# A change to a kernel

A Trainium2 kernel in raw Bass. Each change is traced through the code before it is run; then its result is given, and at the end why.

## The inputs

From the reference program:

~~~python
kernel_name = 'mk_prb_d1_jaxref_r4_80b870'
_drawn_inputs = setup_inputs
def setup_inputs(seed: int=0):
    np.random.seed(seed)
    _w = jnp.asarray
    def _L0_attn_setup():
        import jax, jax.numpy as jnp
        import numpy as np
        HEADS = 32
        key = jax.random.key(seed)
        ks = jax.random.split(key, 5)
        H = 1024
        B, S = (2, 512)
        w_scale = 1.0 / np.sqrt(H)
        return {'x': jax.random.normal(ks[0], (B, S, H), dtype=jnp.float32), 'attn_qkvw': jax.random.normal(ks[1], (H, 3 * H), dtype=jnp.float32) * w_scale, 'attn_qkvb': jax.random.normal(ks[2], (3 * H,), dtype=jnp.float32) * 0.02, 'attn_ow': jax.random.normal(ks[3], (H, H), dtype=jnp.float32) * w_scale, 'attn_ob': jax.random.normal(ks[4], (H,), dtype=jnp.float32) * 0.02}
    _L0_attn_in = _L0_attn_setup()
    def _L0_ffn_setup():
        import jax, jax.numpy as jnp
        import numpy as np
        IN_F = 1024
        OUT_F = 1024
        RANK = 8
        NUM_EXPERTS = 64
        TOP_K = 16
        ROUTER_DIM = 16
        ALPHA = 32
        SCALING = ALPHA / TOP_K
        BOTTLENECK = NUM_EXPERTS * RANK
        key = jax.random.key(seed)
        ks = jax.random.split(key, 5)
        x = jax.random.normal(ks[0], (4, 1024, IN_F), dtype=jnp.float32)
        bound_a = float(np.sqrt(6.0 / IN_F))
        A_w = jax.random.uniform(ks[1], (BOTTLENECK, IN_F), jnp.float32, -bound_a, bound_a)
        B_w = jax.random.normal(ks[2], (OUT_F, BOTTLENECK), dtype=jnp.float32) * 0.02
        Wq_w = jax.random.normal(ks[3], (ROUTER_DIM, IN_F), dtype=jnp.float32) * 0.02
        keys = jax.random.normal(ks[4], (NUM_EXPERTS, ROUTER_DIM), dtype=jnp.float32) * 0.01
        return {'x': x, 'A_w': A_w, 'B_w': B_w, 'Wq_w': Wq_w, 'keys': keys}
    _L0_ffn_in = _L0_ffn_setup()
    _d = {'L0_attn_x': _L0_attn_in['x'], 'L0_attn_attn_qkvw': _L0_attn_in['attn_qkvw'], 'L0_attn_attn_qkvb': _L0_attn_in['attn_qkvb'], 'L0_attn_attn_ow': _L0_attn_in['attn_ow'], 'L0_attn_attn_ob': _L0_attn_in['attn_ob'], 'L0_ffn_A_w': _L0_ffn_in['A_w'], 'L0_ffn_B_w': _L0_ffn_in['B_w'], 'L0_ffn_Wq_w': _L0_ffn_in['Wq_w'], 'L0_ffn_keys': _L0_ffn_in['keys']}
    _x0 = _d['L0_attn_x']
    _d['L0_attn_x'] = jax.random.normal(jax.random.fold_in(jax.random.key(seed), 1), (1, 2048, 1024), dtype=_x0.dtype)
    del _x0
    return _d
def setup_inputs(seed=0):
    import zlib
    import numpy as np
    out = dict(_drawn_inputs(seed))
    spreads = {}
    factors = {'L0_attn_attn_qkvb': 2.833, 'L0_attn_attn_ob': 2.885}
    for name, (base, spread) in spreads.items():
        noise = np.random.default_rng([zlib.crc32(name.encode()), seed]).standard_normal(out[name].shape)
        drawn = base * np.exp(spread * noise) if base else spread * noise
        out[name] = jnp.asarray(drawn.astype(out[name].dtype))
    for name, factor in factors.items():
        out[name] = (out[name] * factor).astype(out[name].dtype)
    return out
~~~

## The kernel

This version passes the check below. Parts that the changes do not touch are left out, as marked.

~~~python
from contextlib import ExitStack
import concourse.bass as bass
from concourse import mybir
F32 = mybir.dt.float32
F32R = mybir.dt.float32r
ALU = mybir.AluOpType
ACT = mybir.ActivationFunctionType
AX_X = mybir.AxisListType.X
P = 128
T = 2048
D = 1024
HEADS = 32
HD = D // HEADS
SCALE = HD ** -0.5
EPS = 1e-5
KT = D // P
TT = T // P
NQ = 512
QB = T // NQ
CHUNK = NQ // P
EXPERTS = 64
RANK = 8
BOTTLENECK = EXPERTS * RANK
ROUTER = 16
SCALING = 2.0
LOWEST = -3.0e38
ROUTER_BLOCK = 0
QK_BLOCKS = 2 * D // P
V_BLOCKS = D // P
Z_BLOCKS = BOTTLENECK // P
V0 = 1 + QK_BLOCKS
Z0 = V0 + V_BLOCKS
# ... lines 33 to 45 stand in the diff
    if isinstance(value, int) and value <= 0:
        return
    eng.wait_ge(sem, value)
def project_inputs(nc, x, wcat, keys_t, qk_scr, v_scr, gate_scr, cz_scr):
    with ExitStack() as ctx:
        def sb(name, shape, dt=F32):
            return ctx.enter_context(nc.sbuf_tensor(name, shape, dt))
        def sem(name):
            return ctx.enter_context(nc.semaphore(name))
        xhi = sb("xhi", [P, KT, T], F32R)
        xlo = sb("xlo", [P, KT, T], F32R)
        wraw = sb("wraw", [P, 2, WROW])
        whi = sb("whi", [P, 2, KT * P], F32R)
        wlo = sb("wlo", [P, 2, KT * P], F32R)
        ehi = sb("ehi", [P, 2, T])
        elo = sb("elo", [P, 2, T])
        stage = sb("stage", [P, 2 * T])
        ident = sb("ident", [P, P])
# ... lines 64 to 67 left out
        top = sb("top", [P, TT, 16])
        gsum = sb("gsum", [P, TT, 2])
        ps = ctx.enter_context(nc.psum_tensor("ps_a", [P, 8, NQ], F32))
        ps_flat = ps[:, :, :].rearrange("p b n -> p (b n)")
# ... lines 72 to 74 left out
        sc_flat = stage[:, T:T + TT * EXPERTS]
        sc = sc_flat.rearrange("p (t e) -> p t e", e=EXPERTS)
        left_flat = stage[:, T + TT * EXPERTS:T + 2 * TT * EXPERTS]
        left = left_flat.rearrange("p (t e) -> p t e", e=EXPERTS)
        gate_t = stage[0:EXPERTS, 0:T]
# ... lines 80 to 112 left out
        def product(blk, nb):
            return 2 * nb + blk + 1 if isinstance(blk, int) and blk < 2 else quarter(blk, nb)
        def hi_count(blk, nb):
            return 4 * blk + nb - 3
        def transposed(t):
            u = t % 2
            return ps[:, 4 + 2 * u:6 + 2 * u, :].rearrange("p b (k n) -> p (b k) n", n=P)
# ... lines 120 to 123 left out
        def _(sp):
            def load_w(blk, slot):
                sp.dma_start(wraw[:, slot, :], wcat[bass.ds(blk, 1), :, :].rearrange("a p n -> (a p) n")) \
                    .then_inc(w_loaded[slot], 16)
# ... lines 128 to 131 left out
            def store_qk(blk, u):
                row = (blk - 1) * P
                for part, ev in ((0, ehi), (1, elo)):
                    sp.dma_start(qk_scr[part, bass.ds(row, P), :], ev[:, u, :]).then_inc(stored[u], 16)
# ... lines 136 to 140 left out
            with sp.Fori(1, QB) as c:
                for t in range(CHUNK):
                    sp.wait_ge(xn_ready, CHUNK * c + t - CHUNK + 1)
                    sp.dma_start(x_in[:, t, :], x[bass.ds((CHUNK * c + t) * P, P), :]).then_inc(x_loaded[t], 16)
# ... lines 145 to 168 left out
            for b in range(Z_BLOCKS):
                blk, u = Z0 + b, b % 2
                sp.wait_ge(lo_done, quarter(blk, 3))
                for half in range(2):
                    c = slice(half * T // 2, (half + 1) * T // 2)
                    sp.dma_start(cz_scr[D + b * P:D + (b + 1) * P, c], elo[:, u, c]).then_inc(stored[u], 16)
# ... lines 175 to 180 left out
        def _(pool):
            pool.memset(ident[:, :], 0.0).then_inc(ident_done, 1)
# ... lines 183 to 194 left out
        def _(pe):
            pe.wait_ge(ident_done, 2)
            def transpose_x(c, half):
                for t in (2 * half, 2 * half + 1):
                    n = CHUNK * c + t
                    pe.wait_ge(xn_ready, n + 1)
                    wait(pe, xlo_done, n - 1)
                    for k in range(KT):
                        last = pe.transpose(ps[:, 4 + 2 * (t % 2) + k // 4, (k % 4) * P:(k % 4 + 1) * P],
                                            xn[:, t, k * P:(k + 1) * P], ident[:, :])
                    last.then_inc(xt_ready, 1)
            def project(slot, nb):
                n = 0
                tk = bass.ds(nb * NQ, NQ)
                for k in range(KT):
                    wk = slice(k * P, (k + 1) * P)
                    for w, xx in ((whi, xhi), (whi, xlo), (wlo, xhi)):
                        last = pe.matmul(ps_flat[:, tk], w[:, slot, wk], xx[:, k, tk],
                                         start=(n == 0), stop=(n == 3 * KT - 1))
                        n += 1
                last.then_inc(mm_ready, 1)
            def qk_block(u, blk):
                pe.wait_ge(wlo_done, blk + 1)
                for nb in range(QB):
                    wait(pe, lo_done, quarter(blk - 1, nb))
# ... lines 220 to 238 left out
            for t in range(TT):
                last = pe.matmul(ps[:, 6 + t // 8, (t % 8) * EXPERTS:(t % 8 + 1) * EXPERTS],
                                 qr_t[:, t * P:(t + 1) * P], keys[:, :], start=True, stop=True)
            last.then_inc(score_ready, 1)
            qk_block(1, 2)
            pe.wait_ge(gate_ready, 1)
            for t in range(TT):
                last = pe.transpose(ps[0:EXPERTS, 4 + t // 4, (t % 4) * P:(t % 4 + 1) * P], sc[:, t, :], ident[:, :])
            last.then_inc(gtr_ready, 1)
# ... lines 248 to 251 left out
            def transpose_v(u, blk, nb):
                pe.wait_ge(hi_done, hi_count(blk, nb))
                pe.wait_ge(lo_done, quarter(blk, nb) - 2)
                for t in range(4):
                    c = slice(nb * NQ + t * P, nb * NQ + (t + 1) * P)
                    last = pe.transpose(ps[:, 4 + nb % 2, t * P:(t + 1) * P], ehi[:, u, c], ident[:, :])
                last.then_inc(vtr_ready, 1)
# ... lines 259 to 271 left out
        def _(act):
            def round_w(blk, slot, loads):
                act.wait_ge(w_loaded[slot], 16 * loads)
                wait(act, mm_ready, product(blk - 2, 3) if not isinstance(blk, int) or blk >= 2 else 0)
                act.activation(whi[:, slot, :], wraw[:, slot, 0:KT * P], ACT.Copy).then_inc(whi_done, 1)
# ... lines 277 to 302 left out
            def part(i, rounded):
# ... lines 304 to 324 left out
        def _(dve):
            def normalise(c, half):
                for t in (2 * half, 2 * half + 1):
                    n = CHUNK * c + t
                    dve.wait_ge(x_loaded[t], 16 * (c + 1))
                    for part in range(2):
                        dve.bn_stats(stats[:, t, part, :], x_in[:, t, part * 512:(part + 1) * 512]) \
                            .then_inc(stats_done, 1)
                    dve.wait_ge(stats_done, 2 * n + 2)
                    dve.sem_inc(stats_seen, 1)
                    dve.bn_aggr(mv[:, t, :], stats[:, t, :, :]).then_inc(mean_done, 1)
                    dve.wait_ge(mean_done, n + 1)
                    dve.tensor_scalar(mv[:, t, 1:2], mv[:, t, 1:2], EPS, None, ALU.add).then_inc(var_ready, 1)
                for t in (2 * half, 2 * half + 1):
                    n = CHUNK * c + t
                    dve.wait_ge(std_ready, n + 1)
                    dve.reciprocal(std[:, t, 1:2], std[:, t, 0:1]).then_inc(rstd_done, 1)
                    dve.wait_ge(rstd_done, n + 1)
                    wait(dve, xt_ready, n - CHUNK + 1)
                    dve.tensor_scalar(xn[:, t, :], x_in[:, t, :], mv[:, t, 0:1], std[:, t, 1:2],
                                      ALU.subtract, ALU.mult).then_inc(xn_ready, 1)
# ... lines 346 to 359 left out
            with dve.Fori(1, QB) as c:
                normalise(c, 0)
                rest_x(c - 1, 1)
                normalise(c, 1)
                rest_x(c, 0)
                router_query(c - 1)
            rest_x(QB - 1, 1)
            router_query(QB - 1)
            def rest(u, blk):
                for nb in range(QB):
                    c = slice(nb * NQ, (nb + 1) * NQ)
                    dve.wait_ge(hi_done, hi_count(blk, nb))
                    dve.scalar_tensor_tensor(out=elo[:, u, c].bitcast(F32R), in0=ps[:, nb, :],
                                             scalar=wraw[:, (u + 1) % 2, KT * P:WROW], in1=ehi[:, u, c],
                                             op0=ALU.add, op1=ALU.subtract).then_inc(lo_done, 1)
# ... lines 375 to 379 left out
            def before():
                dve.wait_ge(top_step, steps[0])
            dve.wait_ge(score_ready, 1)
            done(dve.tensor_copy(sc_flat, ps[:, 6:8, :].rearrange("p b n -> p (b n)")))
            before()
            for t in range(TT):
                done(dve.max(top[:, t, 0:8], sc[:, t, :]))
            before()
            for t in range(TT):
                done(dve.match_replace(left[:, t, :], top[:, t, 0:8], sc[:, t, :], LOWEST))
            before()
            for t in range(TT):
                done(dve.max(top[:, t, 8:16], left[:, t, :]))
            before()
            for t in range(TT):
                done(dve.match_replace(left[:, t, :], top[:, t, 8:16], left[:, t, :], LOWEST))
            before()
            done(dve.tensor_tensor(left_flat, left_flat, sc_flat, ALU.not_equal))
            before()
            dve.tensor_tensor(sc, sc, top[:, :, 0:1].broadcast_to([P, TT, EXPERTS]), ALU.subtract) \
                .then_inc(shifted_ready, 1)
            dve.wait_ge(gexp_ready, 1)
            done(dve.tensor_tensor(sc_flat, sc_flat, left_flat, ALU.mult))
            before()
            done(dve.tensor_reduce(gsum[:, :, 0:1], sc, AX_X, ALU.add))
            before()
            done(dve.reciprocal(gsum[:, :, 1:2], gsum[:, :, 0:1]))
            before()
            done(dve.tensor_scalar(gsum[:, :, 0:1], gsum[:, :, 1:2], SCALING, None, ALU.mult))
            before()
            dve.tensor_tensor(sc, sc, gsum[:, :, 0:1].broadcast_to([P, TT, EXPERTS]), ALU.mult) \
# ... lines 411 to 413 left out
            dve.tensor_copy(gate_t, ps[0:EXPERTS, 4:8, :].rearrange("p b n -> p (b n)")).then_inc(gate_t_ready, 1)
            with dve.Fori(1, QK_BLOCKS // 2) as i:
# ... lines 416 to 418 left out
            with dve.Fori(QK_BLOCKS // 2, (QK_BLOCKS + V_BLOCKS) // 2) as i:
                for u, blk in pair(i):
                    dve.wait_ge(stored[u], 32 * i)
                    for nb in range(QB):
                        dve.wait_ge(vtr_ready, quarter(blk - V0, nb))
                        dve.tensor_copy(elo[:, u, nb * NQ:(nb + 1) * NQ], ps[:, 4 + nb % 2, :]).then_inc(lo_done, 1)
            for b in range(Z_BLOCKS):
                blk, u = Z0 + b, b % 2
                dve.wait_ge(stored[u], 32 * ((blk - 1) // 2))
                dve.wait_ge(gates_loaded[u], 16 * RANK * (b // 2 + 1))
                for nb in range(QB):
                    c = slice(nb * NQ, (nb + 1) * NQ)
                    dve.wait_ge(mm_ready, quarter(blk, nb))
                    dve.tensor_tensor(elo[:, u, c], ps[:, nb, :], gates[:, u, c], ALU.mult).then_inc(lo_done, 1)
def attend(nc, qk_scr, v_scr, recip_scr, cz_scr, w2, w_early, early_loaded):
    with ExitStack() as ctx:
        def sb(name, shape, dt=F32):
            return ctx.enter_context(nc.sbuf_tensor(name, shape, dt))
        def sem(name):
            return ctx.enter_context(nc.semaphore(name))
        kp = [sb(f"kp{s}", [P, T], F32R) for s in range(SLOTS)]
        qp = [sb(f"qp{s}", [P, T], F32R) for s in range(SLOTS)]
# ... lines 441 to 446 stand in the diff
        sums_q = sb("sums_q", [P, T // P])
        recip_q = sb("recip_q", [P, T // P])
# ... lines 449 to 460 stand in the diff
        v_loaded = [sem(f"v_loaded{s}") for s in range(SLOTS)]
        negmax_loaded = [sem(f"negmax_loaded{s}") for s in range(SLOTS)]
        st_ready = sem("st_ready")
# ... lines 464 to 472 stand in the diff
        sums_spread = sem("sums_spread")
        recip_done = sem("recip_done")
        recip_stored = sem("recip_stored")
# ... lines 476 to 535 stand in the diff
                        .then_inc(sums_spread, 16)
                sp.wait_ge(recip_done, h + 1)
                sp.dma_start(recip_scr.rearrange("(p c) -> p c", p=P), recip_q[:, :]).then_inc(recip_stored, 16)
                sp.wait_ge(recip_stored, 16 * (h + 1))
# ... lines 540 to 567 stand in the diff
        def _(pool):
            pool.memset(ident[:, :], 0.0).then_inc(ident_done, 1)
            pool.wait_ge(ident_done, 1)
            pool.affine_select(out=ident[:, :], in_=ident[:, :], compare_op=ALU.not_equal, fill=1.0,
                               base=0, pattern=[[-1, P]], channel_multiplier=1).then_inc(ident_done, 1)
            pool.memset(ones[:, :], 1.0).then_inc(ones_done, 1)
            for s in range(SLOTS):
# ... lines 575 to 768 stand in the diff
            return ctx.enter_context(nc.sbuf_tensor(name, shape, dt))
        def sem(name):
            return ctx.enter_context(nc.semaphore(name))
        whi = sb("w2hi", [P, OUT_KT, D], F32R)
        wlo = sb("w2lo", [P, OUT_KT, D], F32R)
        w_late = sb("w2_late", [P, OUT_KT - EARLY, D])
        craw = sb("craw", [P, 2, OUT_KT, P])
        chi = sb("chi", [P, 2, OUT_KT, P], F32R)
        clo = sb("clo", [P, 2, OUT_KT, P], F32R)
        xt = sb("xt", [P, 2, D])
        ob = sb("ob", [P, D])
        res = sb("res", [P, 2, D])
        ps = ctx.enter_context(nc.psum_tensor("ps_c", [P, 8, NQ], F32))
        w_loaded = [sem(f"w2_loaded{k}") for k in range(EARLY, OUT_KT)]
# ... lines 783 to 798 left out
        def _(sp):
            def load(i, u):
                tok = bass.ds((2 * i + u) * P, P)
                sp.dma_start(craw[:, u, :, :], cz_scr[:, tok].rearrange("(k p) t -> p k t", p=P)) \
                    .then_inc(c_loaded[u], 16)
                sp.dma_start(xt[:, u, :], x[tok, :]).then_inc(x_loaded[u], 16)
            load(0, 0)
# ... lines 806 to 808 left out
            load(0, 1)
            with sp.Fori(0, TT // 2 - 1) as i:
                for u in range(2):
# ... lines 812 to 814 left out
                    load(i + 1, u)
                    sp.dma_start(out[bass.ds((2 * i + u) * P, P), :], res[:, u, :]).then_inc(out_stored[u], 16)
            for u in range(2):
                n = TT - 1 + u
                sp.wait_ge(res_ready, n)
                sp.dma_start(out[(n - 1) * P:n * P, :], res[:, u, :]).then_inc(out_stored[u], 16)
            for u in range(2):
                sp.wait_ge(out_stored[u], 16 * TT // 2)
        @block.gpsimd
        def _(pool):
            pool.wait_ge(ob_loaded, 16)
            with pool.Fori(0, TT // 2) as i:
                for u in range(2):
                    pool.wait_ge(x_loaded[u], 16 * (i + 1))
                    pool.tensor_tensor(xt[:, u, :], xt[:, u, :], ob[:, :], ALU.add).then_inc(xb_done, 1)
        @block.tensor
        def _(pe):
            def tile(i, u, first=False):
                pe.wait_ge(chi_done, 2 * i + u + 1)
                pe.wait_ge(clo_done, 2 * i + u + 1)
                wait(pe, res_ready, 2 * i + u - 1)
                n = 0
                for k in range(OUT_KT):
                    if first:
                        pe.wait_ge(whi_done, k + 1)
                        pe.wait_ge(wlo_done, k + 1)
                    for c, w in ((chi, whi), (chi, wlo), (clo, whi)):
                        for b in range(2):
                            last = pe.matmul(ps[:, 2 * u + b, :], c[:, u, k, :], w[:, k, b * NQ:(b + 1) * NQ],
                                             start=(n == 0), stop=(n == 3 * OUT_KT - 1))
                        n += 1
                last.then_inc(mm_ready, 1)
            tile(0, 0, True)
            tile(0, 1)
            with pe.Fori(1, TT // 2) as i:
# ... lines 850 to 852 left out
        def _(act):
            def split(i, u):
                act.wait_ge(c_loaded[u], 16 * (i + 1))
                wait(act, mm_ready, 2 * i + u - 1)
                act.activation(chi[:, u, :, :], craw[:, u, :, :], ACT.Copy).then_inc(chi_done, 1)
            def split_w(k):
                act.wait_ge(early_loaded if k < EARLY else w_loaded[k - EARLY], 16)
                act.activation(whi[:, k, :], raw_w(k), ACT.Copy).then_inc(whi_done, 1)
# ... lines 861 to 870 left out
        def _(dve):
# ... lines 872 to 879 left out
            def finish(i, u):
                dve.wait_ge(mm_ready, 2 * i + u + 1)
                dve.wait_ge(xb_done, 2 * i + u + 1)
                wait(dve, out_stored[u], 16 * i)
                dve.tensor_tensor(res[:, u, :], ps[:, 2 * u:2 * u + 2, :].rearrange("p b n -> p (b n)"),
                                  xt[:, u, :], ALU.add).then_inc(res_ready, 1)
# ... lines 886 to 900 left out
def build(nc, x, wcat, keys_t, w2, bias, out):
    qk_scr = nc.dram_tensor("qk_scr", [2, 2 * D, T], F32, kind="Internal").ap()
    v_scr = nc.dram_tensor("v_scr", [V_BLOCKS, P, T], F32, kind="Internal").ap()
    gate_scr = nc.dram_tensor("gate_scr", [EXPERTS, T], F32, kind="Internal").ap()
    recip_scr = nc.dram_tensor("recip_scr", [T], F32, kind="Internal").ap()
    cz_scr = nc.dram_tensor("cz_scr", [D + BOTTLENECK, T], F32, kind="Internal").ap()
# ... lines 907 to 938 left out
~~~

## The check

Each version is built for the chip and then run in the instruction-level simulator with its race detector on. The run must end, and the outputs must be finite and agree with the reference within bounds. A version can fail by a data race, a semaphore race, a deadlock, NaN or inf, wrong values, a read of memory that it has not written, or a refusal by the build. The simulator fills memory that was never written with NaN and refuses most reads of bytes that still belong to an earlier tile.

## Change 1, to the kernel above

~~~diff
--- before.py
+++ after.py
@@ -33,13 +33,17 @@
 BLOCKS = Z0 + Z_BLOCKS
 WROW = KT * P + 1
 PACK = 3 * HD
-POOL_TILES = [0, 1, 2, 3, 4, 6, 7, 8, 9, 11, 12, 14]
+BASE_TILE = 0
+CHAIN_TILES = [2, 5, 8, 11, 14]
+POOL_TILES = [1, 3, 4, 6, 7, 9, 10, 12, 13, 15]
 LAST_POOL_TILES = [0, 1, 2, 3, 4, 6, 8, 10]
-POOL_OPS = len(POOL_TILES) - 1
-LEAD = 3
-POOL_SUMS_AT, TAKE_SUMS_AT, RECIPROCAL_AT, NORMALISE_AT = 3, 4, 8, 10
+LAST_ONES_TILES = [5, 7, 9, 11, 12, 13, 14, 15]
+LAST = HEADS - 1
+SLOTS = 3
 RING = 8
-SLOTS = 4
+LEAD = 4
+TRANSPOSED_AT = TT - LEAD + 1
+SUMS_AT, TAKE_SUMS_AT, RECIPROCAL_AT, NORMALISE_AT = 4, 5, 9, 10
 OUT_KT = KT + Z_BLOCKS
 EARLY = 6
 def wait(eng, sem, value):
@@ -441,6 +445,7 @@
         vh = [sb(f"vh{s}", [P, TT, HD]) for s in range(SLOTS)]
         probs = [sb(f"probs{s}", [P, T]) for s in range(RING)]
         psum_p = [sb(f"psum_p{s}", [P, T]) for s in range(2)]
+        psum_q = [sb(f"psum_q{s}", [P, T]) for s in range(2)]
         raw_ctx = [sb(f"raw_ctx{s}", [P, NQ]) for s in range(2)]
         out_ctx = [sb(f"out_ctx{s}", [P, NQ]) for s in range(2)]
         sums_b = sb("sums_b", [P, NQ])
@@ -449,12 +454,12 @@
         recip_b = sb("recip_b", [P, NQ])
         part_max = [sb(f"part_max{s}", [P, TT, QB]) for s in range(2)]
         row_max = [sb(f"row_max{s}", [P, TT]) for s in range(2)]
-        neg_max = [sb(f"neg_max{s}", [TT, P]) for s in range(SLOTS)]
+        neg_max = [sb(f"neg_max{s}", [TT, P]) for s in range(2)]
         ones = sb("ones", [P, HD])
         ident = sb("ident_b", [P, P])
         ps = ctx.enter_context(nc.psum_tensor("ps_b", [P, 8, NQ], F32))
-        ST_BANKS, MAX_BANKS = 2, 4
-        MAX_BANK, PV_BANK, SUM_BANK = 2, 6, 7
+        ST_BANKS, RING_BANKS = 3, 4
+        RING_BANK, PV_BANK = 3, 7
         ident_done = sem("b_ident_done")
         ones_done = sem("ones_done")
         kq_loaded = [sem(f"kq_loaded{s}") for s in range(SLOTS)]
@@ -464,9 +469,12 @@
         exp_done = sem("exp_done")
         pv_done = sem("pv_done")
         pool_done = sem("pool_done")
+        cleared = sem("cleared")
+        chained = sem("chained")
         mx_ready = sem("mx_ready")
         mx_free = sem("mx_free")
         rowmax_ready = sem("rowmax_ready")
+        neg_ready = sem("neg_ready")
         raw_done = sem("raw_done")
         sum_ready = sem("sum_ready")
         sums_taken = sem("sums_taken")
@@ -476,60 +484,82 @@
         recip_loaded = sem("recip_loaded")
         ctx_ready = sem("ctx_ready")
         ctx_stored = [sem("ctx_stored0"), sem("ctx_stored1")]
-        TRANSPOSED_AT = TT - LEAD
-        UNITS = QB * TT + 1
-        LAST = (HEADS // SLOTS - 1, SLOTS - 1)
-        def head(g, j, ahead=0):
-            return g + (j + ahead) // SLOTS, (j + ahead) % SLOTS
-        def number(g, j):
-            return SLOTS * g + j
-        def is_last(g, j):
-            return isinstance(g, int) and (g, j) == LAST
-        def st_bank(g, j, b):
-            return b % (QB if is_last(g, j) else ST_BANKS)
-        def target(g, j, t):
-            return (*head(g, j, 1 if t + LEAD < TT else 2), (t + LEAD) % TT)
-        def has_maxima(g, j, t):
-            return not isinstance(g, int) or number(*target(g, j, t)[:2]) < HEADS
-        def unit(g, j, t, b):
-            r = QB * (TT + LEAD) + 1 + QB * t + b + (1 if t > TRANSPOSED_AT else 0)
-            return SLOTS * UNITS * g + UNITS * j + r, (UNITS * j + r) % MAX_BANKS
-        def transposed_unit(g, j):
-            return unit(g, j, TRANSPOSED_AT, QB if has_maxima(g, j, TRANSPOSED_AT) else 0)
-        def tiles(g, j):
-            by_pool = LAST_POOL_TILES if is_last(g, j) else POOL_TILES
-            return by_pool, [t for t in range(TT) if t not in by_pool]
-        def pool_count(g, j, t):
-            return POOL_OPS * number(g, j) + max(1, tiles(g, j)[0].index(t))
-        def scheduled(engine, body):
-            body(-1, SLOTS - 1, False, False)
-            for j in range(SLOTS):
-                body(0, j, True, j > 0)
-            with engine.Fori(1, LAST[0]) as g:
-                for j in range(SLOTS):
-                    body(g, j, True, True)
-            for j in range(SLOTS):
-                body(LAST[0], j, True, True)
+        def target(h, t):
+            return (h + 1, t + LEAD) if t + LEAD < TT else (h + 2, t + LEAD - TT)
+        def has_maxima(h, t):
+            return target(h, t)[0] < HEADS
+        def first_step(h):
+            return 0 if h >= 0 else -LEAD
+        ring_order = []
+        for h in range(-1, HEADS):
+            for t in range(first_step(h), TT):
+                if has_maxima(h, t):
+                    ring_order += [("max", h, t, b) for b in range(QB)]
+                if t == SUMS_AT and h >= 1:
+                    ring_order.append(("sum", h - 1, 0, 0))
+                if t == TRANSPOSED_AT and h < LAST:
+                    ring_order.append(("flip", h + 1, 0, 0))
+        ring_order.append(("sum", LAST, 0, 0))
+        ring_place = {u: n for n, u in enumerate(ring_order)}
+        maxima_until = [0]
+        for u in ring_order:
+            maxima_until.append(maxima_until[-1] + (u[0] == "max"))
+        def ring_bank(u):
+            return RING_BANK + ring_place[u] % RING_BANKS
+        def maxima_count(u):
+            return maxima_until[ring_place[u] + 1]
+        def wait_ring(eng, u):
+            n = ring_place[u] - RING_BANKS
+            if n < 0:
+                return
+            kind, h = ring_order[n][:2]
+            if kind == "max":
+                eng.wait_ge(mx_free, maxima_until[n + 1])
+            elif kind == "sum":
+                eng.wait_ge(sums_taken, h + 1)
+            else:
+                eng.wait_ge(neg_ready, h + 1)
+        def pool_tiles(h):
+            return LAST_POOL_TILES if h == LAST else POOL_TILES
+        def pool_adds(h):
+            return (len(POOL_TILES) - 1) * h
+        def pool_count(h, t):
+            return pool_adds(h) + max(1, pool_tiles(h).index(t))
+        def chain_count(h, t):
+            return 16 * (len(CHAIN_TILES) * h + CHAIN_TILES.index(t) + 1)
+        def based(h, t):
+            return h < LAST and t == BASE_TILE
+        def slot(h, t):
+            return ((TT - 1) * h + t - (1 if h < LAST else 0)) % RING
+        def tile(h, t):
+            return psum_q[h % 2] if based(h, t) else probs[slot(h, t)]
+        previous = {}
+        held = {}
+        for h in range(HEADS):
+            for t in range(TT):
+                if not based(h, t):
+                    previous[h, t] = held.get(slot(h, t))
+                    held[slot(h, t)] = (h, t)
         block = ctx.enter_context(nc.Block())
         @block.sync
         def _(sp):
-            def load(g, j):
-                h = number(g, j)
+            def load(h):
+                s = h % SLOTS
                 q_row, k_row = h * HD, h * HD + D
                 for r, hl in enumerate((0, 1, 0)):
-                    sp.dma_start(kp[j][r * HD:(r + 1) * HD, :].bitcast(F32), qk_scr[hl, bass.ds(k_row, HD), :]) \
-                        .then_inc(kq_loaded[j], 16)
+                    sp.dma_start(kp[s][r * HD:(r + 1) * HD, :].bitcast(F32), qk_scr[hl, k_row:k_row + HD, :]) \
+                        .then_inc(kq_loaded[s], 16)
                 for r, hl in enumerate((0, 0, 1)):
-                    sp.dma_start(qp[j][r * HD:(r + 1) * HD, :].bitcast(F32), qk_scr[hl, bass.ds(q_row, HD), :]) \
-                        .then_inc(kq_loaded[j], 16)
-                src = v_scr[bass.ds(g, 1), :, :].rearrange("a p (t c) -> (a p) t c", c=P)[:, :, j * HD:(j + 1) * HD]
-                sp.dma_start(vh[j][:, :, :], src).then_inc(v_loaded[j], 16)
-            def load_negmax(g, j):
-                n, _ = transposed_unit(*head(g, j, -1))
-                sp.wait_ge(mx_free, n + 1)
-                sp.dma_start(qp[j][PACK:PACK + 1, :].bitcast(F32), neg_max[j][:, :]).then_inc(negmax_loaded[j], 16)
-            def invert_sums(g, j):
-                h = number(g, j)
+                    sp.dma_start(qp[s][r * HD:(r + 1) * HD, :].bitcast(F32), qk_scr[hl, q_row:q_row + HD, :]) \
+                        .then_inc(kq_loaded[s], 16)
+                c = h % 4 * HD
+                sp.dma_start(vh[s][:, :, :], v_scr[h // 4].rearrange("p (t c) -> p t c", c=P)[:, :, c:c + HD]) \
+                    .then_inc(v_loaded[s], 16)
+            def load_negmax(h):
+                s = h % SLOTS
+                sp.wait_ge(neg_ready, h + 1)
+                sp.dma_start(qp[s][PACK:PACK + 1, :].bitcast(F32), neg_max[h % 2][:, :]).then_inc(negmax_loaded[s], 16)
+            def invert_sums(h):
                 sp.wait_ge(sums_taken, h + 1)
                 for b in range(QB):
                     sp.dma_start(sums_q[b * HD:(b + 1) * HD, :], sums_b[b * HD:b * HD + 1, :]) \
@@ -540,28 +570,26 @@
                 for b in range(QB):
                     sp.dma_start(recip_b[b * HD:(b + 1) * HD, :],
                                  recip_scr[b * NQ:(b + 1) * NQ].partition_broadcast(HD)).then_inc(recip_loaded, 16)
-            def store_ctx(g, j):
-                h = number(g, j)
-                sp.wait_ge(ctx_ready, h + 1)
+            def store_ctx(h):
                 for b in range(QB):
-                    sp.dma_start(cz_scr[bass.ds(h * HD, HD), b * NQ:(b + 1) * NQ],
-                                 out_ctx[j % 2][b * HD:(b + 1) * HD, :]).then_inc(ctx_stored[j % 2], 16)
-            for j in range(SLOTS):
-                load(0, j)
+                    sp.wait_ge(ctx_ready, QB * (h + 1))
+                    sp.dma_start(cz_scr[h * HD:(h + 1) * HD, b * NQ:(b + 1) * NQ],
+                                 out_ctx[h % 2][b * HD:(b + 1) * HD, :]).then_inc(ctx_stored[h % 2], 16)
+            for h in range(SLOTS):
+                load(h)
             sp.dma_start(w_early[:, :, :], w2[0:EARLY * P, :].rearrange("(k p) n -> p k n", p=P)) \
                 .then_inc(early_loaded, 16)
-            def period(g, j, attends, before):
-                gb, jb = head(g, j, -1)
-                if before:
-                    sp.wait_ge(pv_done, 16 * number(g, j))
-                    if not isinstance(gb, int) or gb < LAST[0]:
-                        load(gb + 1, jb)
-                    invert_sums(gb, jb)
-                    store_ctx(gb, jb)
-                if not is_last(g, j):
-                    load_negmax(*head(g, j, 1))
-            scheduled(sp, period)
-            store_ctx(*LAST)
+            load_negmax(0)
+            for h in range(HEADS):
+                if h >= 1:
+                    sp.wait_ge(pv_done, TT * h)
+                    if h + 2 < HEADS:
+                        load(h + 2)
+                    invert_sums(h - 1)
+                    store_ctx(h - 1)
+                if h < LAST:
+                    load_negmax(h + 1)
+            store_ctx(LAST)
             for s in range(2):
                 sp.wait_ge(ctx_stored[s], 16 * QB * HEADS // 2)
         @block.gpsimd
@@ -575,194 +603,202 @@
                 pool.wait_ge(ones_done, s + 1)
                 pool.memset(kp[s][PACK:PACK + 1, :].bitcast(F32), 1.0).then_inc(ones_done, 1)
             pool.wait_ge(ones_done, SLOTS + 1)
-            def period(g, j):
-                h = number(g, j)
-                acc = psum_p[j % 2]
-                mine, _ = tiles(g, j)
-                wait(pool, sum_ready, h - 1)
-                for n, t in enumerate(mine[1:]):
-                    pool.wait_ge(exp_done, 64 * h + 4 * t + 4)
-                    if n:
-                        pool.wait_ge(pool_done, pool_count(g, j, mine[n]))
-                    pool.tensor_tensor(acc[:, :], (acc if n else probs[0])[:, :], probs[t % RING][:, :], ALU.add) \
-                        .then_inc(pool_done, 1)
-            for j in range(SLOTS):
-                period(0, j)
-            with pool.Fori(1, LAST[0]) as g:
-                for j in range(SLOTS):
-                    period(g, j)
-            for j in range(SLOTS):
-                period(LAST[0], j)
+            def add(h, t):
+                n = pool_tiles(h).index(t)
+                acc = psum_p[h % 2]
+                if n == 1:
+                    wait(pool, sum_ready, h - 1)
+                else:
+                    pool.wait_ge(pool_done, pool_adds(h) + n - 1)
+                pool.wait_ge(exp_done, 64 * h + 4 * t + 4)
+                first = acc if n > 1 else tile(h, pool_tiles(h)[0])
+                pool.tensor_tensor(acc[:, :], first[:, :], tile(h, t)[:, :], ALU.add).then_inc(pool_done, 1)
+            def chain(h, t):
+                if t == CHAIN_TILES[0]:
+                    pool.wait_ge(pv_done, TT * h + BASE_TILE + 1)
+                else:
+                    pool.wait_ge(chained, chain_count(h, t) - 16)
+                pool.wait_ge(exp_done, 64 * h + 4 * t + 4)
+                pool.sem_inc(cleared, 1)
+                pool.dma_start(psum_q[h % 2][:, :], tile(h, t)[:, :], accum_op=ALU.add).then_inc(chained, 16)
+            for h in range(HEADS):
+                for t in range(TT):
+                    if h < LAST and t in CHAIN_TILES:
+                        chain(h, t)
+                    if t in pool_tiles(h)[1:]:
+                        add(h, t)
         @block.tensor
         def _(pe):
             pe.wait_ge(ident_done, 2)
             pe.wait_ge(ones_done, 1 + SLOTS)
-            def scores_t(g, j, t, b):
-                h = number(g, j)
-                banks = QB if is_last(g, j) else ST_BANKS
-                if banks == ST_BANKS or t:
-                    wait(pe, exp_done, 64 * h + 4 * t + b - banks + 1)
-                elif b < ST_BANKS:
-                    pe.wait_ge(exp_done, 64 * h + b - ST_BANKS + 1)
-                pe.matmul(ps[:, st_bank(g, j, b), :], kp[j][0:PACK + 1, t * P:(t + 1) * P],
-                          qp[j][0:PACK + 1, b * NQ:(b + 1) * NQ], start=True, stop=True).then_inc(st_ready, 1)
-            def scores(g, j, t, b):
-                gn, jn, tn = target(g, j, t)
-                n, bank = unit(g, j, t, b)
-                wait(pe, mx_free, n - MAX_BANKS + 1)
+            def scores_t(h, t, b):
+                n = 64 * h + 4 * t + b
+                s = h % SLOTS
+                wait(pe, exp_done, n - ST_BANKS + 1)
+                pe.matmul(ps[:, n % ST_BANKS, :], kp[s][0:PACK + 1, t * P:(t + 1) * P],
+                          qp[s][0:PACK + 1, b * NQ:(b + 1) * NQ], start=True, stop=True).then_inc(st_ready, 1)
+            def scores(h, t, b):
+                hn, tn = target(h, t)
+                s = hn % SLOTS
+                u = ("max", h, t, b)
+                wait_ring(pe, u)
                 if tn == 0 and b == 0:
-                    pe.wait_ge(kq_loaded[jn], 16 * 6 * (gn + 1))
-                pe.matmul(ps[:, MAX_BANK + bank, :], qp[jn][0:PACK, tn * P:(tn + 1) * P],
-                          kp[jn][0:PACK, b * NQ:(b + 1) * NQ], start=True, stop=True).then_inc(mx_ready, 1)
-            def transpose_max(g, j):
-                gn, jn = head(g, j, 1)
-                n, bank = transposed_unit(g, j)
-                pe.wait_ge(rowmax_ready, number(gn, jn) + 1)
-                pe.wait_ge(mx_free, n - MAX_BANKS + 1)
-                pe.transpose(ps[0:TT, MAX_BANK + bank, 0:P], row_max[jn % 2][:, :], ident[:, :]).then_inc(mx_ready, 1)
-            def values(g, j, t):
-                h = number(g, j)
+                    pe.wait_ge(kq_loaded[s], 16 * 6 * (hn // SLOTS + 1))
+                pe.matmul(ps[:, ring_bank(u), :], qp[s][0:PACK, tn * P:(tn + 1) * P],
+                          kp[s][0:PACK, b * NQ:(b + 1) * NQ], start=True, stop=True).then_inc(mx_ready, 1)
+            def transpose_max(h):
+                u = ("flip", h, 0, 0)
+                pe.wait_ge(rowmax_ready, h + 1)
+                wait_ring(pe, u)
+                pe.transpose(ps[0:TT, ring_bank(u), 0:P], row_max[h % 2][:, :], ident[:, :]).then_inc(mx_ready, 1)
+            def values(h, t):
                 pe.wait_ge(exp_done, 64 * h + 4 * t + 4)
                 if t == 0:
-                    pe.wait_ge(v_loaded[j], 16 * (g + 1))
+                    pe.wait_ge(v_loaded[h % SLOTS], 16 * (h // SLOTS + 1))
                     wait(pe, raw_done, h)
                 for b in range(QB):
-                    last = pe.matmul(ps[b * HD:(b + 1) * HD, PV_BANK, :], vh[j][:, t, :],
-                                     probs[t % RING][:, b * NQ:(b + 1) * NQ], start=(t == 0), stop=(t == TT - 1))
-                if t not in tiles(g, j)[1]:
+                    last = pe.matmul(ps[b * HD:(b + 1) * HD, PV_BANK, :], vh[h % SLOTS][:, t, :],
+                                     tile(h, t)[:, b * NQ:(b + 1) * NQ], start=(t == 0), stop=(t == TT - 1))
+                if not (h == LAST and t in LAST_ONES_TILES):
                     last.then_inc(pv_done, 1)
-            def sums(g, j, t):
-                mine = tiles(g, j)[1]
-                if t not in mine:
+            def sum_of(bank, data, start, stop):
+                for b in range(QB):
+                    last = pe.matmul(ps[b * HD:(b + 1) * HD, bank, :], ones[:, :], data[:, b * NQ:(b + 1) * NQ],
+                                     start=start, stop=stop)
+                return last
+            def sums(h):
+                u = ("sum", h, 0, 0)
+                wait_ring(pe, u)
+                pe.wait_ge(chained, chain_count(h, CHAIN_TILES[-1]))
+                sum_of(ring_bank(u), psum_q[h % 2], True, False)
+                pe.wait_ge(pool_done, pool_count(h, POOL_TILES[-1]))
+                sum_of(ring_bank(u), psum_p[h % 2], False, True).then_inc(sum_ready, 1)
+            def last_sums(t):
+                u = ("sum", LAST, 0, 0)
+                if t == LAST_ONES_TILES[0]:
+                    wait_ring(pe, u)
+                sum_of(ring_bank(u), tile(LAST, t), t == LAST_ONES_TILES[0], False).then_inc(pv_done, 1)
+            def step(h, t):
+                for b in range(QB):
+                    if h >= 0:
+                        scores_t(h, t, b)
+                    if has_maxima(h, t):
+                        scores(h, t, b)
+                if h < 0:
                     return
-                if t == mine[0]:
-                    wait(pe, sums_taken, number(g, j))
-                for b in range(QB):
-                    last = pe.matmul(ps[b * HD:(b + 1) * HD, SUM_BANK, :], ones[:, :],
-                                     probs[t % RING][:, b * NQ:(b + 1) * NQ], start=(t == mine[0]), stop=False)
-                last.then_inc(pv_done, 1)
-            def pool_sums(g, j):
-                h = number(g, j)
-                pe.wait_ge(pool_done, POOL_OPS * h + len(tiles(g, j)[0]) - 1)
-                for b in range(QB):
-                    last = pe.matmul(ps[b * HD:(b + 1) * HD, SUM_BANK, :], ones[:, :],
-                                     psum_p[j % 2][:, b * NQ:(b + 1) * NQ], start=False, stop=True)
-                last.then_inc(sum_ready, 1)
-            def period(g, j, attends, has_before):
-                gb, jb = head(g, j, -1)
-                if attends:
-                    pe.wait_ge(negmax_loaded[j], 16 * (g + 1))
-                for t in range(0 if attends else -LEAD, TT):
-                    late = (gb, jb, TT - 1) if t == 0 else (g, j, t - 1)
-                    has_late = has_before if t == 0 else attends
-                    for b in range(QB):
-                        if attends:
-                            scores_t(g, j, t, b)
-                        if has_maxima(g, j, t):
-                            scores(g, j, t, b)
-                    if has_late:
-                        values(*late)
-                        sums(*late)
-                    if t == POOL_SUMS_AT and has_before:
-                        pool_sums(gb, jb)
-                    if t == TRANSPOSED_AT and not is_last(g, j):
-                        transpose_max(g, j)
-            scheduled(pe, period)
-            values(*LAST, TT - 1)
-            sums(*LAST, TT - 1)
-            pool_sums(*LAST)
+                if t == 0 and h >= 1:
+                    values(h - 1, TT - 2)
+                    values(h - 1, TT - 1)
+                if h < LAST:
+                    if t % 2 == 0 and t >= 2:
+                        values(h, t - 2)
+                        values(h, t - 1)
+                elif t >= 1:
+                    values(h, t - 1)
+                    if t - 1 in LAST_ONES_TILES:
+                        last_sums(t - 1)
+                if t == SUMS_AT and h >= 1:
+                    sums(h - 1)
+            for h in range(-1, HEADS):
+                if h >= 0:
+                    pe.wait_ge(negmax_loaded[h % SLOTS], 16 * (h // SLOTS + 1))
+                for t in range(first_step(h), TT):
+                    step(h, t)
+                    if t == TRANSPOSED_AT and h < LAST:
+                        transpose_max(h + 1)
+            values(LAST, TT - 1)
+            last_sums(TT - 1)
+            pe.wait_ge(pool_done, pool_count(LAST, LAST_POOL_TILES[-1]))
+            sum_of(ring_bank(("sum", LAST, 0, 0)), psum_p[LAST % 2], False, True).then_inc(sum_ready, 1)
         @block.scalar
         def _(act):
-            def take_raw(g, j):
-                h = number(g, j)
-                act.wait_ge(pv_done, 16 * (h + 1))
-                wait(act, ctx_ready, h - 1)
-                act.activation(raw_ctx[j % 2][:, :], ps[:, PV_BANK, :], ACT.Copy).then_inc(raw_done, 1)
-            def take_sums(g, j):
-                h = number(g, j)
+            def take_raw(h):
+                act.wait_ge(pv_done, TT * (h + 1))
+                wait(act, ctx_ready, QB * (h - 1))
+                act.activation(raw_ctx[h % 2][:, :], ps[:, PV_BANK, :], ACT.Copy).then_inc(raw_done, 1)
+            def take_sums(h):
                 act.wait_ge(sum_ready, h + 1)
                 wait(act, sums_spread, 16 * QB * h)
-                act.activation(sums_b[:, :], ps[:, SUM_BANK, :], ACT.Copy).then_inc(sums_taken, 1)
-            def period(g, j, has_before=True):
-                h = number(g, j)
+                act.activation(sums_b[:, :], ps[:, ring_bank(("sum", h, 0, 0)), :], ACT.Copy).then_inc(sums_taken, 1)
+            def wait_tile(h, t):
+                if based(h, t):
+                    wait(act, sum_ready, h - 1)
+                    return
+                if previous[h, t] is None:
+                    return
+                hp, tp = previous[h, t]
+                act.wait_ge(pv_done, TT * hp + tp + 1)
+                if hp < LAST and tp in CHAIN_TILES:
+                    act.wait_ge(chained, chain_count(hp, tp))
+                elif tp in pool_tiles(hp):
+                    act.wait_ge(pool_done, pool_count(hp, tp))
+            for h in range(HEADS):
                 for t in range(TT):
-                    gr, jr = (g, j) if t >= RING else head(g, j, -1)
-                    tr = (t - RING) % TT
-                    if has_before or t >= RING:
-                        act.wait_ge(pv_done, 16 * h + t - RING + 1)
-                        if tr in tiles(gr, jr)[0]:
-                            act.wait_ge(pool_done, pool_count(gr, jr, tr))
+                    wait_tile(h, t)
                     for b in range(QB):
-                        act.wait_ge(st_ready, 64 * h + 4 * t + b + 1)
-                        act.activation(probs[t % RING][:, b * NQ:(b + 1) * NQ], ps[:, st_bank(g, j, b), :],
+                        n = 64 * h + 4 * t + b
+                        act.wait_ge(st_ready, n + 1)
+                        act.activation(tile(h, t)[:, b * NQ:(b + 1) * NQ], ps[:, n % ST_BANKS, :],
                                        ACT.Exp, scale=SCALE).then_inc(exp_done, 1)
-                        if t == 0 and b == 3 and has_before:
-                            take_raw(*head(g, j, -1))
-                        if t == TAKE_SUMS_AT and b == 3 and has_before:
-                            take_sums(*head(g, j, -1))
-            for j in range(SLOTS):
-                period(0, j, j > 0)
-            with act.Fori(1, LAST[0]) as g:
-                for j in range(SLOTS):
-                    period(g, j)
-            for j in range(SLOTS):
-                period(LAST[0], j)
-            take_raw(*LAST)
+                    if t == 0 and h >= 1:
+                        take_raw(h - 1)
+                    if t == TAKE_SUMS_AT and h >= 1:
+                        take_sums(h - 1)
+            take_raw(LAST)
         @block.vector
         def _(dve):
-            def take_max(g, j, t, b):
-                gn, jn, tn = target(g, j, t)
-                n, bank = unit(g, j, t, b)
-                dve.wait_ge(mx_ready, n + 1)
-                dve.tensor_reduce(part_max[jn % 2][:, tn, b:b + 1], ps[:, MAX_BANK + bank, :], AX_X, ALU.max) \
+            def take_max(h, t, b):
+                hn, tn = target(h, t)
+                u = ("max", h, t, b)
+                dve.wait_ge(mx_ready, maxima_count(u) + flips_before(u))
+                dve.tensor_reduce(part_max[hn % 2][:, tn, b:b + 1], ps[:, ring_bank(u), :], AX_X, ALU.max) \
                     .then_inc(mx_free, 1)
-            def take_transposed(g, j):
-                gn, jn = head(g, j, 1)
-                n, bank = transposed_unit(g, j)
-                wait(dve, negmax_loaded[jn], 16 * gn)
-                dve.wait_ge(mx_ready, n + 1)
-                dve.tensor_scalar(neg_max[jn][:, :].bitcast(F32R), ps[0:TT, MAX_BANK + bank, 0:P], -1.0, None,
-                                  ALU.mult).then_inc(mx_free, 1)
-            def reciprocal(g, j):
-                h = number(g, j)
+            def flips_before(u):
+                h, t = u[1:3]
+                return h + 1 + (1 if t > TRANSPOSED_AT else 0)
+            def take_transposed(h):
+                u = ("flip", h, 0, 0)
+                wait(dve, negmax_loaded[(h - 2) % SLOTS], 16 * ((h - 2) // SLOTS + 1) if h >= 2 else 0)
+                dve.wait_ge(mx_ready, maxima_count(u) + h + 1)
+                dve.tensor_scalar(neg_max[h % 2][:, :].bitcast(F32R), ps[0:TT, ring_bank(u), 0:P], -1.0, None,
+                                  ALU.mult).then_inc(neg_ready, 1)
+            def reciprocal(h):
                 dve.wait_ge(sums_spread, 16 * QB * (h + 1))
                 wait(dve, recip_stored, 16 * h)
                 dve.reciprocal(recip_q[:, :], sums_q[:, :]).then_inc(recip_done, 1)
-            def normalise(g, j):
-                h = number(g, j)
-                dve.wait_ge(raw_done, h + 1)
-                if is_last(g, j):
-                    dve.wait_ge(sum_ready, h + 1)
-                    dve.wait_ge(ctx_ready, h)
-                    dve.reciprocal(recip_b[:, :], ps[:, SUM_BANK, :]).then_inc(recip_done, 1)
-                    dve.wait_ge(recip_done, h + 1)
-                else:
-                    dve.wait_ge(recip_loaded, 16 * QB * (h + 1))
-                wait(dve, ctx_stored[j % 2], 16 * QB * (2 * g + j // 2))
-                dve.tensor_tensor(out_ctx[j % 2][:, :], raw_ctx[j % 2][:, :], recip_b[:, :], ALU.mult) \
+            def normalise(h, part):
+                c = slice(part * P, (part + 1) * P)
+                if part == 0:
+                    dve.wait_ge(raw_done, h + 1)
+                    if h < LAST:
+                        dve.wait_ge(recip_loaded, 16 * QB * (h + 1))
+                    else:
+                        dve.wait_ge(recip_done, h + 1)
+                    wait(dve, ctx_stored[h % 2], 16 * QB * (h // 2))
+                dve.tensor_tensor(out_ctx[h % 2][:, c], raw_ctx[h % 2][:, c], recip_b[:, c], ALU.mult) \
                     .then_inc(ctx_ready, 1)
-            def row_maxima(g, j):
-                gn, jn = head(g, j, 1)
-                n, _ = unit(g, j, TRANSPOSED_AT - 1, QB - 1)
-                dve.wait_ge(mx_free, n + 1)
-                dve.tensor_reduce(row_max[jn % 2][:, :], part_max[jn % 2][:, :, :], AX_X, ALU.max) \
+            def row_maxima(h):
+                dve.wait_ge(mx_free, 64 * (h + 1))
+                dve.tensor_reduce(row_max[h % 2][:, :], part_max[h % 2][:, :, :], AX_X, ALU.max) \
                     .then_inc(rowmax_ready, 1)
-            def period(g, j, attends, has_before):
-                last = is_last(g, j)
-                for t in range(0 if attends else -LEAD, TT):
+            for h in range(-1, HEADS):
+                for t in range(first_step(h), TT):
                     for b in range(QB):
-                        if has_maxima(g, j, t):
-                            take_max(g, j, t, b)
-                    if t == RECIPROCAL_AT and has_before:
-                        reciprocal(*head(g, j, -1))
-                    if t == NORMALISE_AT and has_before:
-                        normalise(*head(g, j, -1))
-                    if t == TRANSPOSED_AT - 1 and not last:
-                        row_maxima(g, j)
-                    if t == TRANSPOSED_AT and not last:
-                        take_transposed(g, j)
-            scheduled(dve, period)
-            normalise(*LAST)
+                        if has_maxima(h, t):
+                            take_max(h, t, b)
+                        if b == 1 and h >= 1 and 0 <= t - NORMALISE_AT < QB:
+                            normalise(h - 1, t - NORMALISE_AT)
+                    if t == RECIPROCAL_AT and h >= 1:
+                        reciprocal(h - 1)
+                    if target(h, t)[1] == TT - 1 and h < LAST:
+                        row_maxima(h + 1)
+                    if t == TRANSPOSED_AT and h < LAST:
+                        take_transposed(h + 1)
+            dve.wait_ge(sum_ready, HEADS)
+            dve.wait_ge(ctx_ready, QB * LAST)
+            dve.reciprocal(recip_b[:, :], ps[:, ring_bank(("sum", LAST, 0, 0)), :]).then_inc(recip_done, 1)
+            for part in range(QB):
+                normalise(LAST, part)
 def project_output(nc, x, w2, bias, cz_scr, w_early, early_loaded, out):
     with ExitStack() as ctx:
         def sb(name, shape, dt=F32):
~~~

### Trace

1. Hunks in order.
   - Constants: SLOTS goes from 4 to 3 and LEAD from 3 to 4. The sixteen tiles of a head split into base 0, chain [2,5,8,11,14] and pool [1,3,4,6,7,9,10,12,13,15].
   - Buffers: `psum_q` is added, and `neg_max` becomes two buffers.
   - PSUM: score banks are 0-2, a ring uses 3-6, and PV is bank 7.
   - Semaphores: `cleared`, `chained` and `neg_ready` are new.
   - Helpers: a ring table, `slot`, `tile` and `previous`; loops are unrolled in Python.
   - SP: per-head loads, negmax, inversion and stores.
   - Pool: adds, plus accumulating DMAs into `psum_q`.
   - PE: values in pairs, and sums through the ring.
   - ACT: `wait_tile`. DVE: split normalise, and `neg_ready`.

2. Space. `psum_q` adds 2 x 8192 = 16384 bytes per partition. One slot fewer removes 8192 + 8192 + 2048 = 18432, and two `neg_max` buffers go as well. The phase shrinks. Three per-slot semaphores leave and three named ones arrive.

3. Does the tile partition cover each head once? 1 + 5 + 10 = 16. For the last head, 8 pool tiles and 8 ones tiles also give 16. The last head's tile 0 is not `based`, so it lives in `probs`. Each `pv_done` count is one per tile: in head 31, `values` skips the ones tiles and `last_sums` increments for them, so the total stays 16.

4. Probability slots. For h < 31, tile t has sequence 15h + t - 1; in head 31 it has 465 + t. Tile (1,1) has sequence 15, and its predecessor is sequence 7, which is (0,8). ACT waits `pv_done` 9 and `chained` 48. Tile (31,0) has sequence 465, and 457 is (30,8), again a chain tile with its wait. For a pool tile, `pool_count` gives 9h + max(1, index), matching nine adds per head. Overwrites of `probs` are covered.

5. Reuse of `psum_q[h % 2]`. ACT waits `sum_ready` h - 1, which `sums(h-2)` raises after reading that buffer. Within a head, the chain begins after `pe` has finished `values(h,0)`, by `pool.wait_ge(pv_done, TT * h + BASE_TILE + 1)`, and after `exp_done` covers tiles 0 and 2. Later chain DMAs wait for the preceding one. The accumulate therefore has no concurrent access to its destination inside a head.

6. Is the DMA legal? It is issued from GpSimd, which the Trainium skill's DMA page requires for accumulation. Both sides are SBUF fp32 [128,2048]. The ALU limit on that page is 2048 elements, which a row meets exactly. All partitions are used, and no destination element repeats.

7. Ring counts. Period -1 takes head 0 tiles 0-15 at t = -4 to 11, which is 64 maxima; `row_maxima(0)` waits 64. The flip follows t = 13. `take_max` at (0,0,0) comes after 80 maxima and one flip, so it needs 81 + 1, and the formula gives 82. For h = 30, t from 12 up has no maxima, and `flip` 31 still has its place. A unit four places back is released by `mx_free`, `sums_taken` or `neg_ready` according to its kind, and each is incremented by its actual reader.

8. Can the sum bank deadlock the ring? After sum(h-1) come max(h,5,0), (5,1), (5,2), and (5,3) reuses its bank. PE issues `scores_t(h,5,3)` before that wait, so ACT can finish tile 5 and run `take_sums`. The cycle does not form. The last head's sum is the final ring unit and nothing later takes its bank. The four quadrants are started separately by `sum_of`.

9. PE and ACT progress. Score bank n % 3 waits for exp n - 3. At h = 1, t = 0, PE issues four scores and then values (0,14) and (0,15), which lets ACT take raw. Values (1,0) are issued at t = 2 and need `raw_done` 1, already reachable. Scores of (1,2) need at most exp 73, which depends on tile (0,9), not on values (1,0). No cycle appears.

10. SP. At h = 1, `pv_done` 16 permits `load(3)` into slot 0, whose head 0 uses are complete. The negmax row of head 2 goes to slot 2. For `neg_max[h % 2]`, DVE waits for the transfer of h - 2. Reciprocal at t = 9 and normalise at t = 10 to 13 follow the sums taken at t = 5. Four `ctx_ready` increments per head match the QB factors. The tail waits `ctx_ready` 124 before overwriting `recip_b`.

11. Is `chained` used by two transfers in flight? Inside a head, `pool.wait_ge(chained, chain_count(h, t) - 16)` prevents it. At a head boundary the other branch runs, and it waits only on `pv_done`. Head 0: chain (0,14) is issued at count 64 and should raise it to 80. Pool then runs `add(0,15)`, which does not wait on that DMA. Next is `chain(1,2)`, needing `pv_done` 17 and `exp_done` 76.

12. Do those two conditions imply that (0,14) has landed? Values (1,0) need exp of (1,0) and `raw_done` 1. PE reaches them after scores of (1,2). ACT through (1,2) waits for tiles (0,8) and (0,9), so at most `chained` 48. The buffer wait of (1,0) is `sum_ready` 0, which is skipped. PE waits for 80 only in `sums(0)` at (1,4), after values (1,0). ACT's wait for (0,14) is at (1,7). Nothing orders completion of (0,14) before issue of (1,2).

13. Consequence: both transfers increment `chained` by 16 while PE waits for `chain_count(0,14)` = 80. From 64, a mix such as 12 increments of the first and 4 of the second meets 80. The Trainium skill's DMA page describes this case: two in-flight DMAs sharing a semaphore can satisfy a wait before the earlier has fully landed, even on one queue. `pool.sem_inc(cleared, 1)` has no waiter and adds no order with the DMA. The same opening exists at each boundary up to head 30; a middle one, h = 15, waits 16 x 75 = 1200 in `sums(14)` with chain (15,2) possibly issued.

14. Is the later count ambiguous too? `chain(1,5)` waits 96, the total of both transfers, so it is sound and the overlap ends there. The exposed waits are PE's 80 and ACT's 80 at (1,7); ACT's comes before a rewrite of the slot the DMA reads. A data race would follow from the same missing order.

15. Weighing: slots, ring, loads and banks close. The open place is the boundary between chain (h-1,14) and (h,2). A simulator that completes one queue strictly in order might produce right numbers, but a detector treating semaphore increments separately should object. The forecast is a semaphore race on `chained`, with some chance that same-queue order is accepted and the version passes.

Verdict before the run: it fails with a semaphore race (chance of passing: 38 in 100).

### Result

The version failed with a semaphore race.

~~~text
SemaphoreRace: PE (I-5470) waits for semaphore $153 chained >= 80, which can be met by Pool (I-3427) (incremented it to 80) and also by Pool (I-3434) (incremented it to 96): on hardware the wait may pass after either.
~~~

## Trying a fix

Steps 11 to 13 found it: I-5470 is the wait in `sums(0)`, I-3427 is `chain(0, 14)` and I-3434 is `chain(1, 2)`. Every head's first chain DMA must wait for the preceding total; `chain` is one place that covers both PE's and ACT's waits.

~~~diff
--- before.py
+++ after.py
@@ -617,6 +617,5 @@
                 if t == CHAIN_TILES[0]:
                     pool.wait_ge(pv_done, TT * h + BASE_TILE + 1)
-                else:
-                    pool.wait_ge(chained, chain_count(h, t) - 16)
+                wait(pool, chained, chain_count(h, t) - 16)
                 pool.wait_ge(exp_done, 64 * h + 4 * t + 4)
                 pool.sem_inc(cleared, 1)
~~~

`chain(1, 2)` now waits for 80, so its increments to 96 come after those that PE and ACT count; all 30 boundaries gain the same order. For `chain(0, 2)` the value is 0 and `wait` skips it. The awaited DMA is already issued and needs nothing later from Pool, so no cycle forms. No buffer or semaphore is added. The remaining risk is another race that this first message hid. Chance of passing: 86 in 100.

The patched version passed the check.

The run bears out the ordering on `chained`; the patched version was not run on a chip. The patch cures the fault and gives up the overlap of a head's tile 14 transfer with the next head's tile 2 transfer. "Must wait" is too strong: a `chained` semaphore per head parity would also separate the counts and keep that overlap, since `chain(h, 2)` comes after PE's and ACT's waits on the counts of head h - 2 (not run).

## Why change 1 failed

The deciding rule is in the message, and the Trainium skill's DMA page gives the same one: up to sixteen engines finish independently, so two DMAs in flight that share a semaphore can meet a wait early. Before the change no accumulating DMA and no `chained` count stood in these lines. On a chip PE could sum `psum_q[0]` before tile 14's addition had fully landed, so harm is possible (not run).

The trace in hindsight. Steps 11 to 13 decided it, and they hold. Recounted: `exp_done` 64 + 8 + 4 = 76; `sums(14)` waits 16 x 75 = 1200; ACT's wait for (0,14) falls at (1,7), sequences 13 and 21; `chain(1,5)` waits 112 - 16 = 96.

The doubt in step 15, whether same-queue order would be accepted, is settled: the checker does not accept it. That guess kept the chance at 38. Step 4's "Overwrites of `probs` are covered" and step 15's claim that the slots close are false for tile 14 of heads 0 to 29: as step 14 shows for (0,14), ACT's wait before it rewrites that slot is ambiguous too. That wait stays in the patched version but is no longer ambiguous there.

To carry over. When DMAs share one completion semaphore and a wait tests an intermediate total, check every DMA that the wait does not count, the first of each outer trip included: its increments must be ordered after that wait, or after the increments that the wait counts. A wait on a compute semaphore serves only if it gives one of these two orders.
